# A change to a kernel

A Trainium2 kernel in raw Bass. Each change is traced through the code before it is run; then its result is given, and at the end why.

## The inputs

From the reference program:

~~~python
kernel_name = 'mk_vit_tower_cls_d1_tok_img256_r4_2c8682'
~~~

The reference program's inputs, by name, type and shape:

~~~text
x: float32 [16, 64, 56, 56]
cls_tok: float32 [1, 1, 64]
L0_tok_W1: float32 [576, 64]
L0_tok_b1: float32 [64]
L0_tok_W2: float32 [64, 576]
L0_tok_b2: float32 [576]
L0_tok_W3: float32 [576, 64]
L0_tok_b3: float32 [64]
L0_attn_A_diag: float32 [64]
L0_attn_B: float32 [64, 64, 2]
L0_attn_C: float32 [64, 64, 2]
L0_attn_D: float32 [64]
L0_attn_dt: float32 [64]
L0_ffn_W_gat: float32 [64, 16]
L0_ffn_att_src: float32 [4, 4]
L0_ffn_att_dst: float32 [4, 4]
L0_ffn_b_gat: float32 [16]
L0_ffn_ln_gamma: float32 [16]
L0_ffn_ln_beta: float32 [16]
L0_ffn_W1: float32 [4, 64, 128]
L0_ffn_b1: float32 [4, 128]
L0_ffn_W2: float32 [4, 128, 64]
L0_ffn_b2: float32 [4, 64]
L0_ffn_edge_index: int32 [2, 262144]
~~~

## The kernel

This version passes the check below. Parts that the changes do not touch are left out, as marked.

~~~python
import concourse.bass as bass
from concourse import mybir
from contextlib import ExitStack
f32 = mybir.dt.float32
i32 = mybir.dt.int32
bf16 = mybir.dt.bfloat16
ALU = mybir.AluOpType
ACT = mybir.ActivationFunctionType
AX = mybir.AxisListType
IMAGES, CH, SIDE = 16, 64, 56
TOKENS = SIDE * SIDE
SEQ = TOKENS + 1
NODES = IMAGES * SEQ
ROWS = 8
CHUNK = ROWS * SIDE
CHUNKS = TOKENS // CHUNK
STEPS = CHUNK + 1
PAD = SIDE + 2
TAPS = 9
FOLD = 4
FP = CHUNK // FOLD
HEADS, EXPERTS = 4, 4
HE = HEADS * EXPERTS
HIDDEN = 128
TW = HE + 2 * HEADS
VW = HEADS + HE
RW = 2 * HEADS + HE
GRAPH_NODES = 16 * 1024
EDGES = 262144
P = 128
COLS = EDGES // P
HALF = COLS // 2
KEY_BASE = 0x30000000
NODE_SHIFT = 14
NODE_MASK = (1 << NODE_SHIFT) - 1
SAMPLE = 32
SAMPLES = COLS // SAMPLE
GRAPH_IMAGES = -(-GRAPH_NODES // SEQ)
EPS = 1e-5
DENOM_EPS = 1e-16
BIG = 1.0e30
TAP_PAIRS = 4
TILES = 2 * TAP_PAIRS + 1
LAST_TILE = TILES - 1
SLOTS = 3
SLOT_ROWS = ROWS + 2
def run(image, first=0, last=CHUNKS):
    return [(image, c) for c in range(first, last)]
LANES = [run(0) + run(1) + run(2, 2) +
# ... lines 50 to 52 left out
NSTEP = len(LANES[0])
GRAPH_STEPS = 19
assert len(LANES[1]) == NSTEP and sorted(LANES[0] + LANES[1]) == [(n, c) for n in range(IMAGES) for c in range(CHUNKS)]
def stored_after(j):
    nodes = set(range(0, NODES, SEQ))
    for lane in LANES:
        for image, c in lane[:j + 1]:
            n0 = image * SEQ + 1 + c * CHUNK
            nodes.update(range(n0, n0 + CHUNK))
    return {k for k in range(GRAPH_NODES // P) if nodes.issuperset(range(k * P, (k + 1) * P))}
TILES_AFTER = [sorted(stored_after(j) - (stored_after(j - 1) if j else set())) for j in range(GRAPH_STEPS)]
assert sum(len(t) for t in TILES_AFTER) == P
def spans(tiles):
    out = []
    for k in tiles:
        if out and out[-1][1] == k:
            out[-1][1] = k + 1
        else:
            out.append([k, k + 1])
    return out
SC = 128
SIZES = [SC] * (COLS // SC - 1) + [96, 32]
SCHUNKS = len(SIZES)
FROM = [sum(SIZES[:k]) for k in range(SCHUNKS)]
assert sum(SIZES) == COLS
def gathered(k):
    return 16 * sum(SIZES[k % 2:k + 1:2])
NO_EDGES = EDGES + P
NT = 512
FF = NT // P
PAIR = 2 * NT
OUT_PAIRS = -(-(NODES - GRAPH_NODES) // PAIR)
GRAPH_PAIRS = GRAPH_NODES // PAIR
PAIRS = OUT_PAIRS + GRAPH_PAIRS
GK = 89
GATE_BATCHES = [GRAPH_NODES, GRAPH_NODES + P * GK, NODES - P * GK]
NODE_BATCHES = [(0, 24), (24, 56), (56, 88), (88, 112), (112, 128)]
NB = 32
SORT_AT = 4
SEARCH_AT = 12
PLACE_AT = 13
STARTS_AT = 26
RAW_AT = 30
PSUM_FROM = GRAPH_STEPS + 4
EARLY_STEPS = 17
SCAN_AFTER_STEP = {31: 0, 37: 1, 43: 2, 49: 3, 54: 4, 59: 5}
SCAN_AFTER_PAIR = {0: 6, 8: 7, 20: 8, 31: 9, 41: 10}
GROUP = 4
BURST = 6
BURSTS_UNTIL = COLS
def turn_source(phase, back):
    src = 0
    for n in range(phase):
        src = 1 - src ^ n % 2
    return 1 - src ^ phase % 2 if back else src
SORTED_IN = 1 - turn_source(6, 1)
def wait(eng, sem, value):
    if value > 0:
        eng.wait_ge(sem, value)
def build(nc, x, cls_tok, tokW1, tokb1, tokW2, tokb2, tokW3, tokb3, A_diag, Bmat, Cmat, Dvec, dtv,
          W_gat, att_src, att_dst, b_gat, ln_gamma, ln_beta, W1, b1, W2, b2, edges, out):
    keys_d = nc.dram_tensor("keys_d", [P * SAMPLES, SAMPLE], f32, kind="Internal").ap()
    starts_d = nc.dram_tensor("starts_d", [GRAPH_NODES + 1, 1], i32, kind="Internal").ap()
    adst_d = nc.dram_tensor("adst_d", [EDGES + P, HEADS], f32, kind="Internal").ap()
    table = nc.dram_tensor("table", [NODES, TW], f32, kind="Internal").ap()
    h_tok = nc.dram_tensor("h_tok", [NODES, CH], f32, kind="Internal").ap()
    xnT = nc.dram_tensor("xnT", [CH, NODES], f32, kind="Internal").ap()
    partial = nc.dram_tensor("partial", [NO_EDGES + 1, RW], f32, kind="Internal").ap()
    outputs_d = nc.dram_tensor("outputs_d", [2 * GRAPH_PAIRS * P, FF * EXPERTS * CH], f32, kind="Internal").ap()
    gates = nc.dram_tensor("gates", [NODES, EXPERTS], f32, kind="Internal").ap()
    ctx = ExitStack()
    with ctx:
        def sb(name, shape, dt=f32):
            return ctx.enter_context(nc.sbuf_tensor(name, shape, dt))
        def sem(name):
            return ctx.enter_context(nc.semaphore(name))
        ident = sb("ident", [P, P])
        part_i = sb("part_i", [P, 1], i32)
        part_f = sb("part_f", [P, 1])
        signs = sb("signs", [P, 8])
        bits_i = sb("bits_i", [P, 8], i32)
        bits_f = sb("bits_f", [P, 8])
        center = sb("center", [P, P])
        mean = sb("mean", [P, P])
        eps_c = sb("eps_c", [P, 1])
        w1 = sb("w1", [P, TAP_PAIRS, CH])
# ... lines 139 to 156 left out
        par = sb("par", [P, 16])
        start = sb("start", [P, 2])
        carry = sb("carry", [P, 2 * IMAGES])
        zrow = sb("zrow", [P, PAD])
        base = sb("base", [P, EXPERTS])
        bgat = sb("bgat", [P, HE])
        gam = sb("gam", [P, HE])
        bet = sb("bet", [P, HE])
        betsum = sb("betsum", [P, EXPERTS])
        ns = sb("ns", [P, COLS])
        src_i = sb("src_i", [P, COLS], i32)
        ring_all = sb("ring", [P, 2 * SC * TW])
        ring = [ring_all[:, n * SC * TW:(n + 1) * SC * TW].rearrange("p (a b) -> p a b", b=TW) for n in range(2)]
        res = [sb(f"res{n}", [P, SC, RW]) for n in range(2)]
        raw = [sb(f"raw{n}", [P, SC, HEADS]) for n in range(2)]
        ad = sb("ad", [P, HEADS, SC])
        e = sb("e", [P, HEADS, SC])
        mx = sb("mx", [P, HEADS, SC + 1])
        ex = sb("ex", [P, 2, HEADS, SC])
        msg = sb("msg", [P, HE, SC])
        nb = sb("nb", [P, SC])
        cad = sb("cad", [P, HEADS])
        car = sb("car", [P, RW])
        place = sb("place", [P, P], i32)
        ends_i = sb("ends_i", [P, P], i32)
        fs = sb("fs", [P, 1])
        hs = sb("hs", [P, 1])
        idx = sb("idx", [P, 4], i32)
        idxf = sb("idxf", [P, 4])
        arow = sb("arow", [P, TW])
        ends = sb("ends", [P, 3, VW])
        cin = sb("cin", [P, 2, VW])
        fix = sb("fix", [P, RW])
        fm = sb("fm", [P, 3, VW])
        fixed = sb("fixed", [P, RW])
        none = sb("none", [1, RW])
        keys = [t[:, :, :].rearrange("p a b -> p (a b)")[:, 0:COLS] for t in res]
        dst_in = ns[:, :].bitcast(i32)
        dst_i = ring_all[:, 2 * COLS:3 * COLS].bitcast(i32)
        dst_f = keys[0]
        own_a = res[0][:, :, :].rearrange("p a b -> p (a b)")[:, COLS:COLS + P * HEADS].rearrange("p (a b) -> p a b", b=HEADS)
        SB = SAMPLES // 2
        oh = [ring_all[:, n * SB * P // 2:(n + 1) * SB * P // 2].bitcast(bf16)
              .rearrange("p (a b) -> p a b", b=P) for n in range(2)]
        blocks = ring_all[:, 0:P * SAMPLE].rearrange("p (a b) -> p a b", b=SAMPLE)
        rowbase = sb("rowbase", [P, 1])
        ARENA = 28056
        arena = sb("arena", [P, ARENA])
        at = [0]
        def carve(shape, dt=f32, pool=arena, limit=ARENA):
            n = 1
            for d in shape:
                n *= d
            words = n if dt != bf16 else n // 2
            v = pool[:, at[0]:at[0] + words]
            at[0] += words
            assert at[0] <= limit, at[0]
            v = v if dt == f32 else v.bitcast(dt)
            if len(shape) == 2:
                v = v.rearrange("p (a b) -> p a b", a=shape[0])
            if len(shape) == 3:
                v = v.rearrange("p (a b c) -> p a b c", a=shape[0], b=shape[1])
            return v
        early_words = msg[:, :, :].rearrange("p a b -> p (a b)")
        def early(shape, dt=f32):
            return carve(shape, dt, early_words, HE * SC)
        key = early_words[:, 0:COLS]
        above, shift, zero_f, start_f, incl, next_f = [early([P]) for n in range(6)]
        iota_i, node_i, next_i, starts_i = [early([P], i32) for n in range(4)]
        iota_b = early([P], bf16)
        smp_i = early([2, SAMPLES], i32)
        smp = early([2, SAMPLES], bf16)
        at[0] = 0
# ... lines 230 to 280 left out
        ps = ctx.enter_context(nc.psum_tensor("ps", [P, 8 * NT]))
        def bank(n, k=1):
            return ps[:, n * NT:(n + k) * NT]
# ... lines 284 to 296 left out
        S = {n: sem(n) for n in names}
# ... lines 298 to 300 left out
        raws = [S["raw0"], S["raw1"]]
        gath = [[S["gath00"], S["gath01"]], [S["gath10"], S["gath11"]]]
        search = [S["search0"], S["search1"]]
        scattered = [S["scattered0"], S["scattered1"]]
# ... lines 305 to 308 left out
        yst = [S["yst0"], S["yst1"]]
        nrows = [[S["nrow00"], S["nrow01"]], [S["nrow10"], S["nrow11"]]]
        yin = [S[f"yin{n}"] for n in range(4)]
        WEIGHT_LOADS = 44
        FRONT_OVER = 4
        HALVES = 2 * OUT_PAIRS
        node_view = "(m p j) w -> p m (j w)"
        partial_v = partial[0:EDGES, :].rearrange("(p c) w -> p (c w)", c=COLS)
        adst_v = adst_d[0:EDGES, :].rearrange("(p c) w -> p (c w)", c=COLS)
        off = bass.IndirectOffsetOnAxis
        def node_count(n, half, upto):
            return 16 * sum(j // GROUP % 2 == half for a, b in NODE_BATCHES[n % 2:n + 1:2] for j in range(a, min(b, upto)))
        def x_loads(s):
            return 10 + sum(2 for z in range(2) if LANES[z][s][1] in (0, CHUNKS - 1))
        def x_count(s):
            return 16 * sum(x_loads(t) for t in range(s % SLOTS, s + 1, SLOTS))
        def own_count(j):
            return 16 * sum(len(spans(TILES_AFTER[t])) for t in range(j % 2, j + 1, 2))
        def stage(s, lag):
            j = s - lag
            return j if 0 <= j < NSTEP else None
        def node_of(j, z):
            image, c = LANES[z][j]
            return image * SEQ + 1 + c * CHUNK
        def lower_upper(z):
            return slice(z * CH, (z + 1) * CH)
        def r3(ap):
            return ap.rearrange("p (r q) -> p r q", q=SIDE)
        def slot(tile, s):
            return tile[:, s % SLOTS, :].rearrange("p (r q) -> p r q", q=PAD)
        def tap_view(s, t):
            z, i = t % 2, t // 2
            if t == LAST_TILE:
                return r3(xc[:, s % SLOTS, :])
            if i == TAP_PAIRS - 1:
                return r3(xd[z][:, s % SLOTS, :])
            return slot(xa[z], s)[:, i:i + ROWS, 0:SIDE]
        def gate_of(s, t):
            return bank(1 + t % 3)[:, 0:CHUNK] if s >= PSUM_FROM else gate[t % 3]
        def pair_node(k):
            return (GRAPH_NODES + k * PAIR if k < OUT_PAIRS - 1 else
                    NODES - PAIR if k == OUT_PAIRS - 1 else (k - OUT_PAIRS) * PAIR)
        block = ctx.enter_context(nc.Block())
        @block.sync
        def _(sp):
            d = sp.dma_start
            d(dst_in, edges[1, :].rearrange("(p t) -> p t", t=COLS)).then_inc(S["edges_in"], 16)
            d(src_i[:, :], edges[0, :].rearrange("(p t) -> p t", t=COLS)).then_inc(S["edges_in"], 16)
            n = [0]
            def w(dst, src):
                n[0] += 1
                sp.dma_start(dst, src, allow_slow_non_contiguous=True).then_inc(S["weights_in"], 16)
# ... lines 361 to 391 left out
            def load_rows(s):
                for z in range(2):
# ... lines 394 to 397 left out
                    src = x[image, :, r0:r1, :]
                    va, done, h = slot(xa[z], s), xin[s % SLOTS], lower_upper(z)
                    vd, vc = r3(xd[z][:, s % SLOTS, :]), r3(xc[:, s % SLOTS, :])
                    top, bottom = int(c == 0), int(c == CHUNKS - 1)
                    right = slice(1, SIDE)
                    d(va[0:CH, rows, 1:1 + SIDE], src).then_inc(done, 16)
                    d(va[CH:P, rows, 0:SIDE], src).then_inc(done, 16)
                    d(vd[0:CH, top:ROWS, 0:SIDE - 1], x[image, :, r0:ROWS * c + ROWS - 1, right]).then_inc(done, 16)
                    d(vd[CH:P, :, 0:SIDE - 1], x[image, :, ROWS * c:ROWS * c + ROWS, right]).then_inc(done, 16)
                    d(vc[h, 0:ROWS - bottom, 0:SIDE - 1], x[image, :, ROWS * c + 1:r1, right]).then_inc(done, 16)
                    if top:
                        d(va[:, 0, :], zrow[:, :]).then_inc(done, 16)
                        d(vd[0:CH, 0, :], zrow[0:CH, 0:SIDE]).then_inc(done, 16)
                    if bottom:
                        d(va[:, SLOT_ROWS - 1, :], zrow[:, :]).then_inc(done, 16)
                        d(vc[h, ROWS - 1, :], zrow[h, 0:SIDE]).then_inc(done, 16)
            sp.wait_ge(S["pads_zero"], 1)
            for s in range(SLOTS):
                load_rows(s)
            d(adst_v.rearrange("p (a b) -> p a b", b=P), zero_f.unsqueeze(1).broadcast_to([P, COLS * HEADS // P, P]))\
                .then_inc(S["zeroed"], 16)
            d(partial[EDGES:NO_EDGES, :], zero_f[:, 0:RW]).then_inc(S["zeroed"], 16)
# ... lines 420 to 424 left out
            def store_step(j):
                q = j % 2
                sp.wait_ge(S["tmH_out"], j + 1)
                sp.wait_ge(S["tmX_out"], j + 1)
                for z in range(2):
                    rows = slice(node_of(j, z), node_of(j, z) + CHUNK)
                    d(table[rows, :].rearrange("(p j) w -> p j w", j=FOLD),
                      t_out[q][0:FP, :, z * TW:(z + 1) * TW]).then_inc(tm_st[q], 16)
                    d(h_tok[rows, :].rearrange("(p j) w -> p j w", j=FOLD),
                      h_out[q][0:FP, :, lower_upper(z)]).then_inc(tm_st[q], 16)
                    d(xnT[:, rows], xn[q][lower_upper(z), :]).then_inc(tm_st[q], 16)
# ... lines 436 to 448 left out
            def load_own(j):
                q = j % 2
                sp.wait_ge(tm_st[q], 96 * (j // 2 + 1))
                if j >= 2:
                    wait(sp, own_in[q], own_count(j - 2))
                for k0, k1 in spans(TILES_AFTER[j]):
                    d(own_a[:, k0:k1, :], table[k0 * P:k1 * P, HE + HEADS:TW].rearrange("(k p) w -> p k w", p=P))\
                        .then_inc(own_in[q], 16)
            def load_raw(k):
                cols = slice(FROM[k] * HEADS, (FROM[k] + SIZES[k]) * HEADS)
                d(raw[k % 2][:, 0:SIZES[k], :].rearrange("p a b -> p (a b)"), adst_v[:, cols]).then_inc(raws[k % 2], 16)
            def scan_moves(k):
                sp.wait_ge(S["scan_used"], k + 1)
                d(partial_v[:, FROM[k] * RW:(FROM[k] + SIZES[k]) * RW],
                  res[k % 2][:, 0:SIZES[k], :].rearrange("p a b -> p (a b)")).then_inc(res_st[k % 2], 16)
                if k + 2 < SCHUNKS:
                    load_raw(k + 2)
            sp.wait_ge(S["cls_st"], 48)
            for s in range(NSTEP + 4):
# ... lines 468 to 471 left out
                if j is not None:
                    store_step(j)
                if j is not None and 0 < j < GRAPH_STEPS:
                    load_own(j - 1)
                if j == GRAPH_STEPS - 1:
# ... lines 477 to 482 left out
                if s == RAW_AT:
                    for done in scattered:
                        sp.wait_ge(done, 16 * P // 2)
                    load_raw(0)
                    load_raw(1)
# ... lines 488 to 505 left out
            def load_x(k):
                for z in range(2):
                    n0 = pair_node(k) + z * NT
                    d(xf[k % 2][lower_upper(z), :], xnT[:, n0:n0 + NT]).then_inc(ffx[k % 2], 16)
            def load_h(k):
                n0 = pair_node(k)
                d(hr[k % 2], h_tok[n0:n0 + PAIR, :].rearrange("(z p j) c -> p z j c", z=2, j=FF)).then_inc(ff[k % 2], 16)
                if k < OUT_PAIRS:
                    d(gf[k % 2], gates[n0:n0 + PAIR, :].rearrange("(z p j) c -> p z j c", z=2, j=FF))\
                        .then_inc(ff[k % 2], 16)
            def store_out(k):
                n0 = pair_node(k)
                if k < OUT_PAIRS:
                    sp.wait_ge(S["yo_done"], 2 * k + 2)
                else:
                    sp.wait_ge(S["halves_out"], 2 * (k - OUT_PAIRS) + 2)
                d(out[n0:n0 + PAIR, :].rearrange("(z p j) c -> p z j c", z=2, j=FF), yo[k % 2]).then_inc(ost[k % 2], 16)
# ... lines 523 to 526 left out
            for k in range(PAIRS):
# ... lines 528 to 530 left out
                if k < OUT_PAIRS:
# ... lines 532 to 534 left out
                    if k + 2 < OUT_PAIRS + 2:
                        load_h(k + 2)
                else:
                    for z in range(2):
                        hidx = 2 * (k - OUT_PAIRS) + z
# ... lines 540 to 545 left out
            def load_y(hidx):
                d(yback[hidx % 4], outputs_d[hidx * P:(hidx + 1) * P, :]).then_inc(yin[hidx % 4], 16)
# ... lines 548 to 568 left out
        def _(pool):
# ... lines 570 to 574 left out
            g.memset(mean[:, :], 0.0)
            g.memset(center[:, :], 0.0)
            for t in (w1s, w2s, w3s):
                g.memset(t[:, :], 0.0)
            g.memset(wproj2[:, :], 0.0)
            g.memset(eps_c[:, :], EPS)
            g.memset(none[:, :], 0.0)
            g.iota(iota_i, pattern=[[1, P]], base=0, channel_multiplier=0)
            g.iota(node_i, pattern=[[1, P]], base=0, channel_multiplier=P)
            g.iota(part_i[:, :], pattern=[[1, 1]], base=0, channel_multiplier=1)
            g.drain()
            g.memset(none[:, 0:HEADS], -BIG)
            g.drain()
            for z in range(2):
                h = lower_upper(z)
                g.memset(mean[h, h], 1.0 / CH)
                g.memset(center[h, h], -1.0 / CH)
            g.drain()
            g.affine_select(out=ident[:, :], in_=ident[:, :], compare_op=ALU.not_equal, fill=1.0, base=0,
                            pattern=[[-1, P]], channel_multiplier=1)
            g.affine_select(out=shift, in_=shift, compare_op=ALU.not_equal, fill=1.0, base=1,
                            pattern=[[-1, P]], channel_multiplier=1)
            g.affine_select(out=above, in_=above, compare_op=ALU.is_gt, fill=0.0, base=0,
                            pattern=[[1, P]], channel_multiplier=-1)
            g.drain()
            g.affine_select(out=center[:, :], in_=center[:, :], compare_op=ALU.not_equal,
                            fill=1.0 - 1.0 / CH, base=0, pattern=[[-1, P]], channel_multiplier=1)
            g.drain()
            g.nop().then_inc(S["consts"], 1)
            for t in (*xa, *xd, xc):
                g.memset(t, 0.0)
            g.memset(zrow[:, :], 0.0)
            for n in range(EXPERTS):
                g.memset(base[:, n:n + 1], float(EXPERTS - 1 - n))
            g.drain()
            g.nop().then_inc(S["pads_zero"], 1)
            def rest(n):
                if n % BURST == BURST - 1 and n < BURSTS_UNTIL:
                    g.drain()
            def group_landed(done, n):
                if n % GROUP == 0 and n >= 2 * GROUP:
                    m = n // GROUP
                    pool.wait_ge(done[m % 2], 16 * GROUP * (m // 2))
                return done[n // GROUP % 2]
            def node_group(n, j):
                half = j // GROUP % 2
                if j % GROUP == 0:
                    of = n if j - 2 * GROUP >= NODE_BATCHES[n][0] else n - 1
                    if of >= 0:
                        pool.wait_ge(nrows[of % 2][half], node_count(of, half, j - GROUP))
                return nrows[n % 2][half]
            def gather_group(k, i):
                half = i // GROUP % 2
                if i % GROUP == 0 and i >= 2 * GROUP:
                    pool.wait_ge(gath[k % 2][half], (gathered(k) - 16 * SIZES[k]) // 2 + 16 * (i // GROUP // 2 * GROUP))
                elif i % GROUP == 0 and k:
                    pool.wait_ge(gath[1 - k % 2][half], gathered(k - 1) // 2)
                return gath[k % 2][half]
            pool.wait_ge(S["keys_st"], 16)
            pool.wait_ge(S["search_ready"], 1)
            for k in range(P):
                rest(k)
                done = group_landed(search, k)
                g.indirect_dma_start(out=blocks[:, k, :], out_offset=None, in_=keys_d[:, :],
                                     in_offset=off(ap=place[:, k:k + 1], axis=0)).then_inc(done, 16)
            for done in search:
                pool.wait_ge(done, 16 * P // 2)
            g.nop().then_inc(S["searched"], 1)
            pool.wait_ge(S["place_ready"], 1)
            pool.wait_ge(S["zeroed"], 32)
            def scatter(k, done):
                g.indirect_dma_start(out=adst_d, out_offset=off(ap=place[:, k:k + 1], axis=0),
                                     in_=own_a[:, k, :], in_offset=None).then_inc(done, 16)
            n = 0
            for j in range(EARLY_STEPS):
                wait(pool, own_in[j % 2], own_count(j))
                for k in TILES_AFTER[j]:
                    rest(n)
                    scatter(k, group_landed(scattered, n))
                    n += 1
            pool.wait_ge(S["rows_ready"], 1)
            g.indirect_dma_start(out=arow[:, :], out_offset=None, in_=table[0:GRAPH_NODES, :],
                                 in_offset=off(ap=idx[:, 0:1], axis=0)).then_inc(S["arow_in"], 16)
            for k in range(SCHUNKS):
                if k == 1:
                    for j in range(EARLY_STEPS, GRAPH_STEPS):
                        wait(pool, own_in[j % 2], own_count(j))
                        for tile_k in TILES_AFTER[j]:
                            scatter(tile_k, group_landed(scattered, n))
                            n += 1
                if k >= 2:
                    pool.wait_ge(S["scan_used"], k - 1)
                for j in range(FROM[k], FROM[k] + SIZES[k]):
                    rest(j)
                    done = gather_group(k, j - FROM[k])
                    g.indirect_dma_start(out=ring[k % 2][:, j - FROM[k], :], out_offset=None, in_=table[0:GRAPH_NODES, :],
                                         in_offset=off(ap=src_i[:, j:j + 1], axis=0)).then_inc(done, 16)
            for q in range(2):
                pool.wait_ge(res_st[q], 16 * len(SIZES[q::2]))
            g.indirect_dma_start(out=fix[:, :], out_offset=None, in_=partial[0:EDGES, :],
                                 in_offset=off(ap=idx[:, 1:2], axis=0)).then_inc(S["fix_in"], 16)
            pool.wait_ge(S["fixed_ready"], 1)
            g.indirect_dma_start(out=partial, out_offset=off(ap=idx[:, 2:3], axis=0), in_=fixed[:, :],
                                 in_offset=None).then_inc(S["fixed_st"], 16)
            pool.wait_ge(S["fixed_st"], 16)
            for n, (j0, j1) in enumerate(NODE_BATCHES):
                if n >= 2:
                    pool.wait_ge(S["node_used"], n - 1)
                for j in range(j0, j1):
                    done = node_group(n, j)
                    g.indirect_dma_start(out=nrow[n % 2][:, j - j0, :], out_offset=None, in_=partial[:, :],
                                         in_offset=off(ap=ends_i[:, j:j + 1], axis=0)).then_inc(done, 16)
        @block.tensor
        def _(pe):
            mm = nc.tensor.matmul
            pe.wait_ge(S["weights_in"], 16 * WEIGHT_LOADS)
            pe.wait_ge(S["wp1"], 1)
            N = IMAGES
            lo = slice(0, CH)
            mm(bank(4)[lo, 0:N], center[lo, lo], hT[0][lo, 0:N], start=True, stop=True).then_inc(S["cls_ps"], 1)
            pe.wait_ge(S["cls_sb"], 1)
            mm(bank(5)[lo, 0:N], mean[lo, lo], sq1[lo, 0:N], start=True, stop=True).then_inc(S["cls_ps"], 1)
            pe.wait_ge(S["cls_sb"], 2)
            mm(bank(6)[:, 0:N], b_sb[lo, :], u[0][lo, 0:N], start=True, stop=True).then_inc(S["cls_ps"], 1)
            pe.wait_ge(S["cls_sb"], 3)
            mm(bank(7)[lo, 0:N], c_sb[:, :], y[0][:, 0:N], start=True, stop=True).then_inc(S["cls_ps"], 1)
            pe.wait_ge(S["cls_sb"], 4)
            mm(bank(4)[lo, 0:N], center[lo, lo], h2[0][lo, 0:N], start=True, stop=True).then_inc(S["cls_ps"], 1)
            pe.wait_ge(S["cls_sb"], 5)
            mm(bank(5)[lo, 0:N], mean[lo, lo], sq2[lo, 0:N], start=True, stop=True).then_inc(S["cls_ps"], 1)
# ... lines 705 to 708 left out
            def sort_turns():
# ... lines 710 to 716 left out
                for n in range(28):
                    phase, back, half = n // 4, n // 2 % 2, 1 - n % 2
                    pe.wait_ge(S["half_turned"] if back else S["sorted_part"], n // 4 * 2 + n % 2 + 1)
                    src = turn_source(phase, back)
                    for cb in range(half * 8, half * 8 + 8):
                        m = mm(bank(4 * back, 4)[:, cb * P:(cb + 1) * P], keys[src][:, cb * P:(cb + 1) * P],
                               ident[:, :], is_transpose=True)
                    m.then_inc(S["turned"], 1)
                for b in range(2):
                    pe.wait_ge(S["samples_ready"], b + 1)
                    for i in range(SB):
                        m = mm(bank(1)[:, 0:P], oh[0][:, i, :], oh[1][:, i, :],
                               start=b == 0 and i == 0, stop=b == 1 and i == SB - 1)
                    m.then_inc(S["samples_read"], 1)
                pe.wait_ge(S["rowbase_in"], 1)
                mm(bank(2)[:, 0:1], above, incl[:, P - 1:P], start=True, stop=True).then_inc(S["rowbase_done"], 1)
                pe.wait_ge(S["prev_ready"], 1)
                mm(bank(0)[:, 0:1], shift, dst_f[:, COLS - 1:COLS], start=True, stop=True).then_inc(S["prev_done"], 1)
                pe.wait_ge(S["search_ready"], 1)
                pe.wait_ge(S["prev_read"], 1)
            def turn_places():
                pe.wait_ge(S["place_f_ready"], 1)
                pe.wait_ge(S["hT_done"], PLACE_AT + 1)
                mm(bank(4)[:, 0:P], start_f, ident[:, :], is_transpose=True).then_inc(S["place_turned"], 1)
            def conv(s):
                pe.wait_ge(xin[s % SLOTS], x_count(s))
                wait(pe, S["tmH_out"], min(s - 5, NSTEP) + 1)
                o = bank(0)[:, 0:CHUNK]
                for i in range(TAP_PAIRS):
                    for z in range(2):
                        mm(o[lower_upper(z), :], w1[:, i, :], tap_view(s, 2 * i + z), start=i == 0, stop=False,
                           skip_group_check=True)
                mm(o, w1s[:, :], tap_view(s, LAST_TILE), start=False, stop=True, skip_group_check=True)\
                    .then_inc(S["conv_done"], 1)
            def gate_pair(s, i):
                if i == 0:
                    pe.wait_ge(S["h1_done"], s + 1)
                wait(pe, S["prod_done"] if s >= PSUM_FROM else S["gate_done"], TILES * s + 2 * i - 1)
                for z in range(2):
                    mm(bank(1 + (2 * i + z) % 3)[:, 0:CHUNK], w2[lower_upper(z), i * P:(i + 1) * P],
                       h1[lower_upper(z), :], start=True, stop=True).then_inc(S["g_ps"], 1)
            def gate_last(s):
                pe.wait_ge(S["prod_done"] if s >= PSUM_FROM else S["gate_done"], TILES * s + LAST_TILE - 2)
                mm(bank(1 + LAST_TILE % 3)[:, 0:CHUNK], w2s[:, :], h1, start=True, stop=True).then_inc(S["g_ps"], 1)
            def project_pair(s, i):
                if i == 0:
                    wait(pe, S["hT_done"], s)
                    j2 = stage(s, 3)
                    if j2 is not None:
                        pe.wait_ge(S["ln2_done"], j2 + 1)
                pe.wait_ge(S["prod_done"], TILES * s + 2 * i + 2)
                for z in range(2):
                    mm(bank(4)[lower_upper(z), 0:CHUNK], w3[:, i, :], prod[:, 2 * i + z, :], start=i == 0, stop=False,
                       skip_group_check=True)
            def project_last(s):
                pe.wait_ge(S["prod_done"], TILES * s + TILES)
                mm(bank(4)[:, 0:CHUNK], w3s[:, :], prod[:, LAST_TILE, :], start=False, stop=True,
                   skip_group_check=True).then_inc(S["tok_done"], 1)
# ... lines 775 to 846 left out
            def hidden(k, ee):
                q = k % 2
                if ee == 0:
                    pe.wait_ge(ffx[q], 32 * (k // 2 + 1))
                wait(pe, S["hh_done"], EXPERTS * k + ee - 1)
                for z in range(2):
                    m = mm(hid[ee % 2][:, z * NT:(z + 1) * NT], fw1[lower_upper(z), ee, :], xf[q][lower_upper(z), :],
                           start=True, stop=True)
                m.then_inc(S["hid_done"], 1)
            def second(k, z):
                if z == 0:
                    pe.wait_ge(S["hh_done"], EXPERTS * k + EXPERTS)
                wait(pe, S["yT_done"], 2 * k + z)
                for ee in range(EXPERTS):
                    h, t = ee % 2, ee // 2
                    m = mm(sy[lower_upper(h), t * NT:(t + 1) * NT], fw2[:, ee, :], hh[k % 2][:, z, ee, :],
                           start=True, stop=True)
                m.then_inc(S["s_done"], 1)
            def turn(k, z):
                pe.wait_ge(S["yT_done"], 2 * k + z + 1)
                wait(pe, S["y_read"], 2 * k + z)
                for j in range(FF):
                    for t in range(2):
                        o = j * EXPERTS * CH + t * P
                        m = mm(yps[:, o:o + P], yT[z][:, t, j:NT:FF], ident[:, :], is_transpose=True)
                m.then_inc(S["y_done2"], 1)
# ... lines 873 to 908 left out
        def _(act):
# ... lines 910 to 915 left out
            N = IMAGES
# ... lines 917 to 929 left out
            def sort_copies():
                for phase in range(7):
                    for n, h in enumerate((1, 0)):
                        size = 2 ** (phase + 1)
                        cols = slice(h * HALF, (h + 1) * HALF)
                        act.wait_ge(S["turned"], 4 * phase + n + 1)
                        a(keys[turn_source(phase, 0)][:, cols].rearrange("p (m b) -> p m b", b=size)[:, :, size // 2:size],
                          bank(0, 4)[:, cols].rearrange("p (m b) -> p m b", b=size)[:, :, size // 2:size], ACT.Copy)\
                            .then_inc(S["upper_copied"], 1)
                    act.wait_ge(S["turned"], 4 * phase + 3)
                    a(keys[turn_source(phase, 1)][:, HALF:COLS], bank(4, 4)[:, HALF:COLS], ACT.Copy)\
                        .then_inc(S["upper_copied"], 1)
            def relu(s):
                act.wait_ge(S["conv_done"], s + 1)
                wait(act, S["g_ps"], TILES * s)
                a(h1, bank(0)[:, 0:CHUNK], ACT.Relu, bias=tb1[:, :]).then_inc(S["h1_done"], 1)
            def sigmoids(s, first, last):
                for t in range(first, last):
                    act.wait_ge(S["g_ps"], TILES * s + t + 1)
                    if s < PSUM_FROM:
                        wait(act, S["prod_done"], TILES * s + t - 2)
                    a(gate_of(s, t), bank(1 + t % 3)[:, 0:CHUNK], ACT.Sigmoid, bias=tb2[:, t // 2:t // 2 + 1])\
                        .then_inc(S["gate_done"], 1)
            def scan_exp(k):
                act.wait_ge(S["ex_in"], k + 1)
                n = SIZES[k]
                a(ex[:, :, :, 0:n], ex[:, :, :, 0:n], ACT.Exp).then_inc(S["ex_done"], 1)
            relu(0)
# ... lines 958 to 1009 left out
            def gate_fn(n, K, g):
                act.wait_ge(S["g_sq"], n + 1)
                a(r1[:, 0:K], r1[:, 0:K], ACT.Ln, scale=1.0 / HE, bias=eps_c[:, :])
                nc.scalar.drain()
                a(r1[:, 0:K], r1[:, 0:K], ACT.Exp, scale=-0.5).then_inc(S["g_std"], 1)
                act.wait_ge(S["g_e"], n + 1)
                a(g, g, ACT.Exp, scale=1.0 / HEADS).then_inc(S["g_ex"], 1)
# ... lines 1017 to 1021 left out
            def gelu(k, ee):
                act.wait_ge(S["hid_done"], EXPERTS * k + ee + 1)
                if ee == 0:
                    wait(act, S["s_done"], 2 * k - 2)
                a(hh[k % 2][:, :, ee, :], hid[ee % 2].rearrange("p (z n) -> p z n", z=2), ACT.Gelu,
                  bias=fb1[:, ee:ee + 1]).then_inc(S["hh_done"], 1)
            def with_bias(k, z):
                act.wait_ge(S["s_done"], 2 * k + z + 1)
                wait(act, S["y_done2"], 2 * k + z - 1)
                for t in range(2):
                    m = a(yT[z][:, t, :], sy[:, t * NT:(t + 1) * NT], ACT.Identity, bias=fb2[:, t:t + 1])
                m.then_inc(S["yT_done"], 1)
            def copy_out(k, z):
                m = k - OUT_PAIRS
                act.wait_ge(S["y_done2"], 2 * k + z + 1)
                wait(act, yst[z], 16 * m)
                a(ycopy[z], yps, ACT.Copy)
                nc.scalar.drain()
                nc.scalar.nop().then_inc(S["y_read"], 1)
                nc.scalar.nop().then_inc(S["y_copied"], 1)
# ... lines 1042 to 1067 left out
            a(fm[:, 0:2, :], fm[:, 0:2, :], ACT.Exp).then_inc(S["fix_exd"], 1)
            for n, (j0, j1) in enumerate(NODE_BATCHES):
                act.wait_ge(S["w_in"], n + 1)
                a(sw[:, :, 0:j1 - j0, :], sw[:, :, 0:j1 - j0, :], ACT.Exp).then_inc(S["w_ex"], 1)
# ... lines 1072 to 1080 left out
        def _(dve):
            v = nc.vector
            def seq(*ops):
                for op in ops:
                    op()
                    v.drain()
            def p_(n):
                return par[:, n:n + 1]
# ... lines 1089 to 1091 left out
            for b in range(7):
                v.tensor_scalar(bits_i[:, b:b + 1], part_i[:, :], b, 1, ALU.logical_shift_right, ALU.bitwise_and)
            v.drain()
            v.tensor_copy(bits_f[:, 0:7], bits_i[:, 0:7])
            v.memset(bits_f[:, 7:8], 0.0)
            v.drain()
# ... lines 1098 to 1111 left out
            def exchange(src, dst, size, c0, n, mirrored=False, upper=None):
                halves = size // 2
                s4 = src[:, c0:c0 + n].rearrange("p (m b) -> p m b", b=size)
                h4 = s4 if upper is None else upper[:, c0:c0 + n].rearrange("p (m b) -> p m b", b=size)
                d4 = dst[:, c0:c0 + n].rearrange("p (m b) -> p m b", b=size)
                low, high = s4[:, :, 0:halves], h4[:, :, halves:size]
# ... lines 1118 to 1124 left out
            def stage_all(size, mirrored=False):
                exchange(keys[cur[0]], keys[1 - cur[0]], size, 0, COLS, mirrored)
                cur[0] = 1 - cur[0]
            def by_halves(sizes, after):
                first = cur[0]
                for h in (1, 0):
                    here = first
                    for size in sizes:
                        exchange(keys[here], keys[1 - here], size, h * HALF, HALF)
                        here = 1 - here
                    after(h, here)
                cur[0] = first if len(sizes) % 2 == 0 else 1 - first
            def signed(phase):
                def after(h, here):
                    cols = slice(h * HALF, (h + 1) * HALF)
                    v.tensor_scalar(keys[1 - here][:, cols], keys[here][:, cols], signs[:, phase + 1:phase + 2], None,
                                    ALU.mult).then_inc(S["sorted_part"], 1)
                return after
# ... lines 1143 to 1145 left out
            def sort_stages(n):
                for size, mirrored in early_stages[staged[0]:staged[0] + n]:
                    exchange(keys[cur[0]], keys[1 - cur[0]], size, 0, COLS, mirrored)
                    cur[0] = 1 - cur[0]
                    staged[0] += 1
            piece = [0]
            def sort_piece():
                size, mirrored = early_stages[staged[0]]
                cols = COLS // 2
                exchange(keys[cur[0]], keys[1 - cur[0]], size, piece[0] * cols, cols, mirrored)
                piece[0] += 1
                if piece[0] == 2:
                    piece[0] = 0
                    cur[0] = 1 - cur[0]
                    staged[0] += 1
            sort_stages(8)
            dve.wait_ge(S["weights_in"], 16 * WEIGHT_LOADS)
            wh = wproj[:, 0:HE].unsqueeze(1).broadcast_to([P, 2, HE])
            v.tensor_tensor(wtmp[:, :, :], wh, att_bc[:, :, :], ALU.mult)
            v.drain()
            v.tensor_reduce(wproj[:, HE:TW], wtmp[:, :, :].rearrange("p a (h e) -> p (a h) e", e=EXPERTS),
                            AX.X, ALU.add)
            v.tensor_scalar(c_sb[CH:P, :], c_sb[CH:P, :], -1.0, None, ALU.mult)
            v.tensor_copy(hT[0][0:CH, 0:IMAGES], cls_c[:, 0:1].broadcast_to([CH, IMAGES]))
            v.drain()
            for z in range(2):
# ... lines 1172 to 1225 left out
            N = IMAGES
# ... lines 1227 to 1242 left out
            def sort_rest():
# ... lines 1244 to 1246 left out
                for phase in range(7):
# ... lines 1248 to 1259 left out
                    dve.wait_ge(S["turned"], 4 * phase + 4)
                    exchange(bank(4, 4), keys[1 - cur[0]], COLS, 0, COLS, upper=keys[cur[0]])
                    cur[0] = 1 - cur[0]
                    for b in (10, 9, 8):
                        stage_all(2 ** b)
                    if phase < 6:
                        by_halves([2 ** b for b in range(7, 0, -1)], signed(phase + 1))
                        cur[0] = 1 - cur[0]
                    else:
                        for b in range(7, 0, -1):
                            stage_all(2 ** b)
                assert cur[0] == SORTED_IN
                v.nop().then_inc(S["sorted_part"], 2)
            def sampled_blocks():
# ... lines 1274 to 1280 left out
                for b in range(2):
                    wait(dve, S["samples_read"], b)
                    for n in range(2):
                        v.tensor_tensor(oh[n], smp[:, n, b * SB:(b + 1) * SB].unsqueeze(2).broadcast_to([P, SB, P]),
                                        iota_b.unsqueeze(1).broadcast_to([P, SB, P]), ALU.is_equal)
                    v.drain()
                    v.nop().then_inc(S["samples_ready"], 1)
# ... lines 1288 to 1311 left out
            def segments():
                v.tensor_scalar(src_i[:, :], ki[SORTED_IN], NODE_MASK, None, ALU.bitwise_and)
                v.tensor_tensor(ns[:, 1:COLS], dst_f[:, 1:COLS], dst_f[:, 0:COLS - 1], ALU.is_equal)
                v.memset(car[:, :], 0.0)
                v.drain()
                v.memset(car[:, 0:HEADS], -BIG)
                v.drain()
# ... lines 1319 to 1365 left out
            def turned_places():
                dve.wait_ge(S["place_turned"], 1)
                v.tensor_copy(place[:, :], bank(4)[:, 0:P])
                v.drain()
                v.nop().then_inc(S["place_ready"], 1)
            def scan(k):
                q = k % 2
                n = SIZES[k]
                for done in gath[q]:
                    dve.wait_ge(done, gathered(k) // 2)
                dve.wait_ge(raws[q], 16 * (k // 2 + 1))
                rv = ring[q][:, 0:n, :].rearrange("p c w -> p w c")
# ... lines 1378 to 1422 left out
            def gated(s, first, last):
                for t in range(first, last):
                    dve.wait_ge(S["gate_done"], TILES * s + t + 1)
                    if t == 0:
                        wait(dve, S["tok_done"], s)
                    v.tensor_tensor(r3(prod[:, t, :]), tap_view(s, t), r3(gate_of(s, t)), ALU.mult)\
                        .then_inc(S["prod_done"], 1)
            def carry_of(j, z):
                image = LANES[z][j][0]
                return carry[:, 2 * image:2 * image + 2]
            rate_ps = bank(7)[:, CHUNK:CHUNK + 1]
            def scan_states(j, z, rate):
                image, c = LANES[z][j]
                init = carry_of(j, z) if c else start
                for n in range(2):
                    f = fin[2 * z + n]
                    v.tensor_tensor_scan(f, rate.broadcast_to([P, CHUNK]), f, init[:, n:n + 1], ALU.mult, ALU.add)
# ... lines 1440 to 1527 left out
            def gate_fn(n, K, A1):
                T, G = th[:, 0:K, :], gt[:, 0:K, :]
                R, W = r1[:, 0:K], r2[:, 0:K, :]
                A2, A3 = g2[:, 0:K, :], g3[:, 0:K, :]
                def bc(t):
                    return t[:, :].unsqueeze(1).broadcast_to([P, K, HE])
# ... lines 1534 to 1639 left out
            for n, (k0, k1) in enumerate(NODE_BATCHES):
                K = k1 - k0
                nr = nrow[n % 2][:, 0:K, :]
                ks_n = slice(k0, k1)
                T = th[:, 0:K, :]
                old, new, summed = sw[:, 0, 0:K, :], sw[:, 1, 0:K, :], msum[:, 0:K, :]
                def heads(t):
                    return t.rearrange("p k (h x) -> p k h x", x=EXPERTS)
                def wide(t):
                    return t.unsqueeze(3).broadcast_to([P, K, HEADS, EXPERTS])
                for half in range(2):
                    dve.wait_ge(nrows[n % 2][half], node_count(n, half, k1))
                seq(lambda: v.tensor_tensor(new, nr[:, :, 0:HEADS], self_e[:, ks_n, :], ALU.max),
                    lambda: v.tensor_tensor(old, nr[:, :, 0:HEADS], new, ALU.subtract),
# ... lines 1654 to 1676 left out
_TAP_ORDER = [0, 1, 3, 4, 6, 7, 2, 5, 8]
def kernel(**inputs):
# ... lines 1679 to 1682 left out
    def by_tap(w):
        r = w.reshape(CH, TAPS, -1).transpose(1, 0, 2)[_TAP_ORDER]
        return np.ascontiguousarray(r.reshape(TAPS * CH, -1))
# ... lines 1686 to 1704 left out
    args = [nc.dram_tensor("in_" + k, a.shape, mybir.dt.from_np(a.dtype), kind="ExternalInput").ap()
            for k, a in arrays.items()]
    args.append(nc.dram_tensor("out", [NODES, CH], f32, kind="ExternalOutput").ap())
# ... lines 1708 to 1711 left out
~~~

## The check

Each version is built for the chip and then run in the instruction-level simulator with its race detector on. The run must end, and the outputs must be finite and agree with the reference within bounds. A version can fail by a data race, a semaphore race, a deadlock, NaN or inf, wrong values, a read of memory that it has not written, or a refusal by the build. The simulator fills memory that was never written with NaN and refuses most reads of bytes that still belong to an earlier tile. The race detector takes semaphore waits and drains, with what follows from them, as order. Queue order serves between TensorE's matmuls and transposes, except in the row-tile case below; on another engine it does not order a compute instruction's write after an earlier compute instruction's read, whatever the distance. It also counts as data races, when nothing orders them, two engines on one PSUM bank and 32-partition quadrant, reads included; two matmuls from different row tiles of one tiling mode into one bank and quadrant; and two Pool instructions in which different Q7 cores both read or both write the same 16 partitions, the cores being counted from each operand's start partition. A wait on an engine's compute instruction covers its earlier compute instructions. Most reads of SBUF or PSUM bytes last written under another tensor's name are refused, padding included.

## Change 1, to the kernel above

~~~diff
--- before.py
+++ after.py
@@ -98,8 +98,7 @@
 SCAN_AFTER_STEP = {31: 0, 37: 1, 43: 2, 49: 3, 54: 4, 59: 5}
 SCAN_AFTER_PAIR = {0: 6, 8: 7, 20: 8, 31: 9, 41: 10}
 GROUP = 4
-BURST = 6
-BURSTS_UNTIL = COLS
+PAUSE = 800
 def turn_source(phase, back):
     src = 0
     for n in range(phase):
@@ -190,6 +189,7 @@
         fm = sb("fm", [P, 3, VW])
         fixed = sb("fixed", [P, RW])
         none = sb("none", [1, RW])
+        idle = bits_i[:, 7:8].bitcast(f32)
         keys = [t[:, :, :].rearrange("p a b -> p (a b)")[:, 0:COLS] for t in res]
         dst_in = ns[:, :].bitcast(i32)
         dst_i = ring_all[:, 2 * COLS:3 * COLS].bitcast(i32)
@@ -609,8 +609,8 @@
             g.drain()
             g.nop().then_inc(S["pads_zero"], 1)
             def rest(n):
-                if n % BURST == BURST - 1 and n < BURSTS_UNTIL:
-                    g.drain()
+                if n % GROUP == GROUP - 1:
+                    g.memset(idle.broadcast_to([P, PAUSE]), 0.0)
             def group_landed(done, n):
                 if n % GROUP == 0 and n >= 2 * GROUP:
                     m = n // GROUP
~~~

### Trace

1. Diff hunks.
 - Constants: `BURST` and `BURSTS_UNTIL` go, `PAUSE = 800` comes.
 - New name: `idle = bits_i[:, 7:8].bitcast(f32)`, a [128, 1] view of the last column of `bits_i`. No allocation is added.
 - `rest(n)`: the drain at n = 5, 11, 17, ... becomes `g.memset(idle.broadcast_to([P, PAUSE]), 0.0)` at n = 3, 7, 11, .... No semaphore, PSUM bank or index changes.

2. Who owns the bytes of `idle`? `bits_i = sb("bits_i", [P, 8], i32)` is 32 bytes per partition, and column 7 is bytes 28 to 31. The vector engine writes `bits_i[:, b:b + 1]` for b in range(7), bytes 0 to 27. Its read is `v.tensor_copy(bits_f[:, 0:7], bits_i[:, 0:7])`. The eighth float is set by `v.memset(bits_f[:, 7:8], 0.0)`, another tensor. No printed line reads bytes 28 to 31, so neither a crossing with VectorE nor an unwritten read arises.

3. Is the operand legal? Four bytes at offset 28 of the tensor are aligned for fp32. The source is a constant, the destination is SBUF and GpSimd has that access. Dim 0 steps one row over 128 partitions; the second dim is step 0, count 800. The write stays in column 7 and names one element 800 times with one value, so the order inside the instruction cannot alter the bytes. The DMA warning about a repeated destination concerns DMA descriptors, and this is an engine memset. The Trainium skill does not say that an engine output may not have step 0; a builder refusal remains a small risk.

4. First trips of the search loop. k = 0, 1, 2 issue gathers on `search[0]`; k = 3 runs the memset and then its gather. k = 4 to 6 use `search[1]`; k = 7 runs the second memset. At k = 8, m = 2 and `pool.wait_ge(done[m % 2], 16 * GROUP * (m // 2))` waits for 64 on `search[0]`, met only by gathers 0 to 3. Middle, k = 64: m = 16 waits for 512 = 8 groups of 4 by 16 on `search[0]`; group 16 is not yet issued. Last, k = 127: memset and gather, then both semaphores are waited to 1024. The old drain met none of these values, so the semaphore arithmetic is intact.

5. Are two memsets a race, those of k = 3 and k = 7? No wait stands between them, and both write the same four bytes in each partition. Each starts at partition 0, so core q writes partitions 16q to 16q+15 both times. The GPSIMD reference, in the Trainium skill, says a core starts N+1 when it finishes its share of N, and the hazard it names is between different cores. The check's Pool clause also concerns different cores writing one group of partitions. Nobody reads the bytes, so no write follows a read. Strictness on a same-core write after write is not spelled out by the check, so this stays a residual doubt.

6. Did the removed drain order anything else? Setup memsets, including `none` and `zrow`, have their own drains and nops before `rest` is first called. After that, until the last gather, Pool issues indirect DMAs, waits and a nop. Reuse of `place` after the search is covered by `16 * P // 2` on both `search` semaphores ahead of `S["searched"]`, which reports landed DMAs. `node_search` is partly left out.

7. Scatter and source reuse: `scatter` reads `own_a` inside `res[0]`. The sync queue waits for both `scattered` at 1024 before `load_raw(0)`, and `scan(0)` waits on `raws[0]`. No drain takes part.

8. Ring reuse: for k >= 2 Pool waits `scan_used` at k - 1. For k = 0, i = 8 the wait is 16 * (8 // 4 // 2 * 4) = 64 on `gath[0][0]`. For k = 1, i = 0 and 4 the wait is gathered(0) // 2 = 1024 on each half of `gath[0]`. The last chunk has 32 columns, with memsets at j = 2019, ..., 2047. `scan` is partly left out, but its printed gather waits are unchanged.

9. Outstanding DMAs: groups of four with a wait two groups back keep at most eight unfinished in flight in each stream. Those waits hold without the drain, so descriptor space is still bounded, and every waited increment belongs to an already issued DMA. No cycle is added.

10. Weighing: values are untouched, no stale read appears and no wait loses its producer. The riskiest access is the repeated undrained write of `idle`, closed as far as printed by `bits_i[:, 7:8]` with its fixed start partition and absence of readers. The forecast is a pass, with doubt left for a strict same-engine write rule and the step-0 output.

Verdict before the run: it passes the check (chance of passing: 70 in 100).

### Result

The version was refused by the build.

~~~text
AssertionError: Memset output 0 (bits_i): the access pattern [[8, 128], [0, 800]] ([step, count] pairs, steps in elements) names some elements more than once. No semaphore wait can go between two writes of one instruction, and bass does not define which of them stays (an accumulating DMA loses additions). Name each element once, or split the instruction into several, each waiting for the one before to complete.
  line 1708, in kernel: build(nc, *args)
  line 568, in build: @block.gpsimd
  line 636, in _: rest(k)
  line 613, in rest: g.memset(idle.broadcast_to([P, PAUSE]), 0.0)
~~~

## Trying a fix

Step 3 saw the step of 0 but held it legal because all writes carry one value; the build refuses it by its addresses alone. In `[[8, 128], [0, 800]]`, 8 is the row of `bits_i`, 128 the partitions, and 800 is `PAUSE` from `idle.broadcast_to([P, PAUSE])`. The first call, `rest(k)` in the search loop, stops the build; `rest(n)` and `rest(j)` share the helper. A pause needs distinct elements within each memset. `fix` has 24 words, or 48 bf16 elements, per partition, and printed code first fills it after the last `rest`. Seventeen memsets give 816 elements without another allocation. A drain must then stand before the gather into `fix`, which overwrites those bytes.

~~~diff
--- before.py
+++ after.py
@@ -190,5 +190,5 @@
         fixed = sb("fixed", [P, RW])
         none = sb("none", [1, RW])
-        idle = bits_i[:, 7:8].bitcast(f32)
+        idle = fix[:, :].bitcast(bf16)
         keys = [t[:, :, :].rearrange("p a b -> p (a b)")[:, 0:COLS] for t in res]
         dst_in = ns[:, :].bitcast(i32)
@@ -611,5 +611,6 @@
             def rest(n):
                 if n % GROUP == GROUP - 1:
-                    g.memset(idle.broadcast_to([P, PAUSE]), 0.0)
+                    for _ in range(-(-PAUSE // (2 * RW))):
+                        g.memset(idle, 0.0)
             def group_landed(done, n):
                 if n % GROUP == 0 and n >= 2 * GROUP:
@@ -672,4 +673,5 @@
             for q in range(2):
                 pool.wait_ge(res_st[q], 16 * len(SIZES[q::2]))
+            g.drain()
             g.indirect_dma_start(out=fix[:, :], out_offset=None, in_=partial[0:EDGES, :],
                                  in_offset=off(ap=idx[:, 1:2], axis=0)).then_inc(S["fix_in"], 16)
~~~

Each memset now names 48 different elements, so the refusal should go. The drain orders the last pause before the gather that replaces all of `fix`; no space or semaphore count changes. The remaining risks are back-to-back Pool writes of the same bytes, made by the same cores from partition 0, and a left-out early use of `fix`, which is unlikely because `fix_in` announces its data. A pass is more likely than not. Chance of passing: 72 in 100.

The patched version failed with a data race.

~~~text
RaceCondition: Single-core race (core 0)
WRITE(fix) without proper synchronization with prior op WRITE(fix) which is Pool instruction #43, but this WRITE is only synchronized with Pool instructions through #39.
Prior Instruction I-1912 :  PL Memset out=[dt.bfloat16@fix_set:[[48, 128], [1, 48]]] mode=Const constant=0 
Current Instruction I-1913 :  PL Memset out=[dt.bfloat16@fix_set:[[48, 128], [1, 48]]] mode=Const constant=0 
~~~

### A second try, on top of the first

The first fault is gone: the build no longer refuses the memset. The patch fell short because it took same-core Pool writes as ordered by the queue. The race check reports instructions I-1912 and I-1913, two memsets of `fix` with the same pattern, 48 bf16 elements on 128 partitions. The second overwrites Pool instruction #43 while it is synchronized only through #39. The loop added in `rest` repeats 17 memsets with nothing between them. The same gap separates the last memset of one pause from the first of the next, which step 5 left as a doubt. Each memset therefore needs its own drain after it, inside the loop. That orders both pairs, and also the later gather into `fix`. Larger storage would cure only the pairs within one pause.

~~~diff
--- before.py
+++ after.py
@@ -613,4 +613,5 @@
                     for _ in range(-(-PAUSE // (2 * RW))):
                         g.memset(idle, 0.0)
+                        g.drain()
             def group_landed(done, n):
                 if n % GROUP == 0 and n >= 2 * GROUP:
~~~

Every write of `fix` by Pool is now followed by a drain, which the check counts as order, so the reported pair and the pairs across pauses close. The semaphore counts stay as they were, and the kernel already drained in the same helper. What remains is a fault hidden so far: a left-out access to `fix` on another engine, or some ordering that the longer pauses expose. Both seem unlikely. Chance of passing: 84 in 100.

The patched version passed the check.

The pass confirms a buildable pause and enough order for the check; the patched version was not run on a chip. The patch cures the refusal but over-orders: seventeen drains per pause give up its drain-free part, and the drain before the gather into `fix` is redundant. "Every write of `fix` by Pool is now followed by a drain" holds for the memsets only as far as explicit drains in Pool's section go; that gather, a DMA which Pool issues, has no explicit drain after it there. Excluding early left-out uses of `fix` was a guess.

## Why change 1 failed

The builder's message gives the first rule: a Memset output may name each element only once, and equal values are no exemption. The check gives the second, which the first try's race showed: a wait or a drain, not Pool's queue, orders two Pool writes of one place, even on the same cores. Before the change `rest` held a drain and wrote nothing, so neither rule was touched.

On a chip. The build refuses this version, so no program exists and nothing reaches a chip.

The trace in hindsight. Step 3 went wrong. It read the pattern correctly, "names one element 800 times with one value", and then argued that equal values make the order harmless. That answers which bytes result, not whether a writing operand may have step 0, the question the step had posed. Its possible refusal still ranked as residual doubt in step 10. Step 10 also called the repeated write closed "as far as printed" by its fixed start partition and absence of readers, which meets neither rule. The change puts `broadcast_to` in the output position of `g.memset`, where the printed kernel broadcasts only operands that are read.

The recounted numbers hold: 64 at k = 8, 512 at k = 64, 1024 at the end, gathered(0) // 2 = 1024, and j from 2019 to 2047 in the last chunk.

Step 5 asked the right second question. It found no wait between the memsets of k = 3 and k = 7, yet leaned on their writing from the same cores. The first try's run showed that same cores do not suffice for the check, through two memsets inside one pause; no run tested the pair across pauses alone. Step 9's account of running without any drain was not run, since the patched version drains after every memset.

To carry over. When a change gives an instruction a new output view, such as one from `broadcast_to`, write out its [step, count] pairs and treat a pattern that names an element more than once, as a step of 0 with a count above 1 does, as refused by the builder, even for a memset of one constant. When the write is split into several Pool instructions over the same bytes, put a drain or a wait between them, even if the values and the cores are the same.
